# A change to a kernel

A Trainium2 kernel in raw Bass. Each change is traced through the code before it is run; then its result is given, and at the end why.

## The inputs

From the reference program:

~~~python
kernel_name = 'mk_gnn_resnorm_d1_gnn_r8_120e50'
_drawn_inputs = setup_inputs
def setup_inputs(seed: int=0):
    np.random.seed(seed)
    _w = jnp.asarray
    def _rec_inputs():
        import jax
        import jax.numpy as jnp
        _gk = jax.random.key(seed)
        x = -0.000202 + 1 * jax.random.normal(jax.random.fold_in(_gk, 1), (6250, 128), jnp.float32)
        src = jax.random.randint(jax.random.fold_in(_gk, 2), (100000,), 0, 6250, jnp.int32)
        dst = jnp.minimum((6250 * jax.random.uniform(jax.random.fold_in(_gk, 3), (100000,)) ** 2.0).astype(jnp.int32), 49999)
        _o = jnp.argsort(dst, stable=True)
        src = src[_o]
        dst = dst[_o]
        edge_attr_128 = -8.16379e-05 + 0.999858 * jax.random.normal(jax.random.fold_in(_gk, 12), (100000, 128), jnp.float32)
        return (x, src, dst, edge_attr_128)
    x, src, dst, edge_attr_128 = _rec_inputs()
    def _L0_gnn_setup():
        import jax, jax.numpy as jnp
        import numpy as np
        N, E, D = (6250, 100000, 128)
        SLOPE = 0.2
        key = jax.random.key(seed)
        ks = jax.random.split(key, 8)
        x = jax.random.normal(ks[0], (N, D), dtype=jnp.float32)
        alpha = jax.random.normal(ks[1], (E, D), dtype=jnp.float32)
        Wl = jax.random.normal(ks[2], (D, D), dtype=jnp.float32) / np.sqrt(D).astype(np.float32)
        bl = jax.random.normal(ks[3], (D,), dtype=jnp.float32) * 0.01
        Wr = jax.random.normal(ks[4], (D, D), dtype=jnp.float32) / np.sqrt(D).astype(np.float32)
        br = jax.random.normal(ks[5], (D,), dtype=jnp.float32) * 0.01
        src = jax.random.randint(ks[6], (E,), 0, N, dtype=jnp.int64)
        dst = jax.random.randint(ks[7], (E,), 0, N, dtype=jnp.int64)
        return {'x': x, 'alpha': alpha, 'Wl': Wl, 'bl': bl, 'Wr': Wr, 'br': br, 'src': src, 'dst': dst}
    _L0_gnn_all = _L0_gnn_setup()
    _L0_gnn_in = {k: v for k, v in _L0_gnn_all.items() if k in ('Wl', 'bl', 'Wr', 'br')}
    del _L0_gnn_all
    return {'x': x, 'src': src, 'dst': dst, 'edge_attr_128': edge_attr_128, 'L0_gnn_Wl': _L0_gnn_in['Wl'], 'L0_gnn_bl': _L0_gnn_in['bl'], 'L0_gnn_Wr': _L0_gnn_in['Wr'], 'L0_gnn_br': _L0_gnn_in['br']}
def setup_inputs(seed=0):
    import zlib
    import numpy as np
    out = dict(_drawn_inputs(seed))
    spreads = {}
    factors = {'L0_gnn_bl': 8.0, 'L0_gnn_br': 8.0}
    for name, (base, spread) in spreads.items():
        noise = np.random.default_rng([zlib.crc32(name.encode()), seed]).standard_normal(out[name].shape)
        drawn = base * np.exp(spread * noise) if base else spread * noise
        out[name] = jnp.asarray(drawn.astype(out[name].dtype))
    for name, factor in factors.items():
        out[name] = (out[name] * factor).astype(out[name].dtype)
    return out
~~~

## The kernel

This version passes the check below. Parts that the changes do not touch are left out, as marked.

~~~python
def build_gnn_layer(nc, x, src, dst, edge_attr, w_left, b_left, w_right, b_right, out):
    from contextlib import ExitStack
    import concourse.bass as bass
    from concourse import mybir
    f32, i32, bf16 = mybir.dt.float32, mybir.dt.int32, mybir.dt.bfloat16
    ALU = mybir.AluOpType
    ACT = mybir.ActivationFunctionType
    EngineType = mybir.EngineType
    P = 128
    N, D = x.shape
    E = src.shape[0]
    BLOCKS = -(-N // P)
    ROWS_LAST = N - (BLOCKS - 1) * P
    WIDE = 4
    CHUNKS = -(-E // (8 * P)) * 8
    SHORT = CHUNKS * P - E
    CR, SR = CHUNKS // 8, SHORT // 8
    SPLIT = SHORT * (P - 1)
    PAIRS = CHUNKS + BLOCKS - 1
    STEPS = PAIRS // WIDE
    PR = PAIRS // 8
    GE = WIDE * P
    ROW = 2 * D
    SLOTS = 10
    ATTRS = 5
    LINES = 5
    EDGES = 8
    FIRST = 6
    AHEAD = 4
    LEAD = 6
    FRONT = 16
    BIG = 1.0e38
    SLOPE = 0.2
    EPS = 1.0e-5
    TINY = 1.0e-15
    FAR = 16384.0
    CW = 2 * P + 1
    RUN = P - 1
    CH = 7
    QUAD = 4
    EARLY = 3
    MOST = 4
    QUADS = -(-BLOCKS // QUAD)
    BY_DVE = (9, 11)
    BY_ACT = tuple(q for q in range(QUADS) if q not in BY_DVE)
    ACC = (BLOCKS + WIDE - 1) * P
    SPARE = ACC
    RECIP = [STEPS - 5, STEPS - 3, STEPS - 2, STEPS - 1, STEPS - 1, STEPS, STEPS]
    READY = [(CH * (c + 1) + CHUNKS - 2) // WIDE for c in range(CH)]
# ... lines 50 to 53 left out
    rows_dram = nc.dram_tensor("gather_rows", [N, ROW], f32, kind="Internal").ap()
    chunk_dram = nc.dram_tensor("chunk_rows", [CHUNKS, CW], i32, kind="Internal").ap()
    line_dram = nc.dram_tensor("step_lines", [STEPS, 5 * GE], bf16, kind="Internal").ap()
    ctx = ExitStack()
    with ctx:
        def sb(name, shape, dt=f32):
            return ctx.enter_context(nc.sbuf_tensor(name, shape, dt))
        def pb(name, shape=(P, 512), dt=f32):
            return ctx.enter_context(nc.psum_tensor(name, list(shape), dt))
        def sem(name):
            return ctx.enter_context(nc.semaphore(name))
# ... lines 65 to 72 left out
        edge = sb("edge", [P, EDGES, GE], bf16)
        nodeT = sb("nodeT", [P, P], bf16)
        xg = sb("xg", [P, SLOTS, WIDE, ROW])
        srcT = sb("srcT", [P, PAIRS], i32)
        onehot = sb("onehot", [P, 3, WIDE, P])
        onehotT = sb("onehotT", [P, 2, WIDE * P])
        v = sb("v", [P, 2, WIDE, D])
        lift = sb("lift", [P, WIDE, D])
        B = sb("B", [P, 3, GE])
# ... lines 82 to 85 left out
        ex = sb("ex", [P, 2, 2, WIDE, D])
        step_t = sb("step_t", [P, STEPS * 4], i32)
        step_pe = sb("step_pe", [33, STEPS + 4, 8], i32)
        ident = sb("ident", [P, P])
        minus = sb("minus", [P, P])
        ones = sb("ones", [P, 1])
        ones_b = sb("ones_b", [P, 1], bf16)
        iota_n = sb("iota_n", [P, P])
        iota_p = sb("iota_p", [P, P], i32)
        node = sb("node", [P, P], bf16)
        n2 = sb("n2", [P, P])
        total = sb("total", [P, P])
        n_part = sb("n_part", [P, P])
        node_h = sb("node_h", [P, P], bf16)
        node_c = sb("node_c", [P, 1])
        eight_i = sb("eight_i", [P, 8], i32)
# ... lines 102 to 105 left out
        eps = sb("eps", [P, 1])
        tiny = sb("tiny", [P, 1])
        chunk_at = sb("chunk_at", [PR, 9], i32)
        chunk9 = sb("chunk9", [PR, 9])
        small = sb("small", [PR, 16, 8])
        small_i = sb("small_i", [PR, 4, 8], i32)
        step_f = sb("step_f", [PR, 4, 2, 4])
# ... lines 113 to 120 left out
        wT = flat(ex[:, 1, :, :, :])[:, 0:2 * D]
        attr_f, xg_f = flat(attr[:, :, :, :]), flat(xg[:, :, :, :])
        iota_i = xg_f[:, 0:PAIRS].bitcast(i32)
        iota_f = xg_f[:, 1024:1024 + PAIRS]
        hits = xg_f[0:CR, 3072:3072 + PAIRS].bitcast(bf16).rearrange("p (a k) -> p a k", a=2)
        pair_i = attr_f[0:PR, 0:8 * CW].bitcast(i32).rearrange("p (t c) -> p t c", t=8)
        dst_f = flat(ex[:, 0, :, :, :])[0:PR, :].rearrange("p (t e) -> p t e", t=8)
        dst_rows = xg_f[0:CR, 6656:7680].bitcast(i32).rearrange("p (j e) -> p j e", j=8)
        prev_dst = dst_rows[:, :, 0]
        src_f = xg_f[0:PR, 5120:6144].rearrange("p (t e) -> p t e", t=8)
        early_i = xg_f[0:PR, 6144:6144 + RUN].bitcast(i32)
        early_f = xg_f[0:PR, 6272:6272 + P]
        lines = xg_f[0:PR, 7680:7680 + 5 * GE].bitcast(bf16).rearrange("p (s h e) -> p s h e", s=2, h=5)
        diff = onehot[0:PR, 0:2, :, :].rearrange("p a i n -> p (a i) n")
# ... lines 135 to 138 left out
        ps_u, ps_qT = pb("ps_u"), pb("ps_qT")
        ps_sT = pb("ps_sT")
        ps_q = pb("ps_q")
        ps_z = pb("ps_z")
        ps_w = pb("ps_w", (P, 2, 512))
# ... lines 144 to 146 left out
        ps_right = [ps_qT[:, :], ps_q[:, :], ps_w[:, 0, :], ps_w[:, 1, :]]
        ps_wT = ps_q
        ps_count = ps_w
        ps_col = ps_w[:, 1, 400:409]
        ps_early = ps_q[:, 0:PR]
        ps_ahead = [ps_u[:, :], ps_sT[:, :], ps_w[:, 0, :], ps_w[:, 1, :]]
        ps_t = [ps_z, ps_F]
        ps_y = [(ps_u[:, :], ps_qT[:, :]), (ps_sT[:, :], ps_q[:, :]),
                (ps_z[:, :], ps_F[:, :]), (ps_w[:, 0, :], ps_w[:, 1, :])]
        c_set = sem("c_set"); c_id = sem("c_id"); c_iota = sem("c_iota"); c_done = sem("c_done"); node_ok = sem("node_ok"); p_in = sem("p_in"); none_ok = sem("none_ok")
        w_in_s = sem("w_in_s"); b_in_s = sem("b_in_s"); x_in = [sem(f"x_in{i}") for i in range(CH)]
        chunks_out = sem("chunks_out"); hits_ok = sem("hits_ok");
        col_ps = sem("col_ps"); at_ok = sem("at_ok"); pair_in = sem("pair_in"); srcf_ok = sem("srcf_ok")
        rel_ok = sem("rel_ok"); sq_ok = sem("sq_ok"); high_ok = sem("high_ok"); t_ps = sem("t_ps"); src_sb = sem("src_sb"); lines_ok = sem("lines_ok")
        lines_out = sem("lines_out"); more_out = sem("more_out"); step_ok = sem("step_ok"); step_in = sem("step_in")
        right_ps = sem("right_ps"); r_ok = sem("r_ok"); rv_ok = sem("rv_ok"); zero_ok = sem("zero_ok"); edge_set = sem("edge_set"); wT_ps = sem("wT_ps"); wT_sb = sem("wT_sb")
        xT_ps = sem("xT_ps"); xT_sb = sem("xT_sb"); h_ps = sem("h_ps"); left_ok = sem("left_ok"); bias_ok = sem("bias_ok"); edge_ok = sem("edge_ok");
        rows_out = [sem(f"rows_out{i}") for i in range(QUADS)]; dv = sem("dv"); const_ok = sem("const_ok")
        early_in = sem("early_in"); early_sb = sem("early_sb"); early_ps = sem("early_ps"); early_ok = sem("early_ok")
# ... lines 166 to 173 left out
        u_ps = sem("u_ps"); v_ok = sem("v_ok"); lift_ok = sem("lift_ok"); sT_ps = sem("sT_ps")
        F_ok = sem("F_ok"); B_ok = sem("B_ok"); z_ok = sem("z_ok"); gap_ok = sem("gap_ok"); fixed = sem("fixed"); had_ok = sem("had_ok")
        z_ps = sem("z_ps"); e_ok = sem("e_ok"); e2_ok = sem("e2_ok"); factor_ok = sem("factor_ok"); msg_ok = sem("msg_ok")
# ... lines 177 to 183 left out
        SURE = "the tables are counted on the chip from dst, whose values are nodes"
        def regs(engine, at, tops):
            loaded = nc.values_load_multi_w_load_instructions(
                at, engines=[engine], min_val=0, max_val=max(tops), skip_runtime_bounds_check_because=SURE)[1]
            return [nc.s_assert_within(a, min_val=0, max_val=b, skip_runtime_bounds_check_because=SURE)
                    for a, b in zip(loaded, tops)]
        LAST = (SPARE, BLOCKS * P, P, BLOCKS * P)
        def has(k):
            return 0 <= k < STEPS
        block = ctx.enter_context(nc.Block())
        @block.sync
        def _(sp):
            sp.dma_start(w_in[:, 0, :], w_left).then_inc(w_in_s, 16)
            sp.dma_start(w_in[:, 1, :], w_right).then_inc(w_in_s, 16)
            for c in range(CH):
                b0, b1 = c * CH, min((c + 1) * CH, BLOCKS - 1)
                if c == 1:
                    sp.wait_ge(p_in, 80)
                if c == CH - 1:
                    sp.wait_ge(c_set, 1)
                    sp.dma_start(x_all[0:ROWS_LAST, BLOCKS - 1, :], x[(BLOCKS - 1) * P:N, :])\
                        .then_inc(x_in[c], 16)
# ... lines 206 to 237 left out
            def attr_of(k):
                first = regs(EngineType.SP, step_t[0:1, 4 * k:4 * k + 4], (E - P,) * 4)
                if k >= ATTRS:
                    sp.wait_ge(v_ok, k - ATTRS + 1)
                for i in range(WIDE):
                    sp.dma_start(attr[:, k % ATTRS, i, :], edge_attr[bass.ds(first[i], P), :])\
                        .then_inc(attr_in[k % ATTRS], 16)
            def edge_of(k):
                if k >= EDGES:
                    sp.wait_ge(q_ps, k - EDGES + 1)
                    sp.wait_ge(qT_ps, k - EDGES + 1)
                if k < FIRST:
                    sp.dma_start(edge[2:6, k, :], lines[k // 2:k // 2 + 1, k % 2, 1:5, :]).then_inc(edge_in[k], 16)
                    return
                sp.dma_start(edge[2:6, k % EDGES, :], line_dram[k:k + 1, GE:5 * GE].rearrange("a (r e) -> (a r) e", r=4))\
                    .then_inc(edge_in[k % EDGES], 16)
            def line_of(k):
                if k >= LINES:
                    sp.wait_ge(B_ok, k - LINES + 1)
                sp.dma_start(line[:, k % LINES, 0:GE], line_dram[k:k + 1, 0:GE].broadcast_to([P, GE]))\
                    .then_inc(line_in[k % LINES], 16)
# ... lines 259 to 300 left out
        def _(pool):
            nc.gpsimd.memset(ident[:, :], 0.0).then_inc(c_id, 1)
            nc.gpsimd.iota(iota_i, [[1, PAIRS]], base=0, channel_multiplier=0).then_inc(c_iota, 1)
            nc.gpsimd.iota(eight_i[:, :], [[1, 8]], base=0, channel_multiplier=8).then_inc(c_iota, 1)
            pool.wait_ge(c_id, 1)
            nc.gpsimd.affine_select(out=ident[:, :], in_=ident[:, :], compare_op=ALU.not_equal, fill=1.0,
                                    base=0, pattern=[[-1, P]], channel_multiplier=1).then_inc(c_id, 1)
            nc.gpsimd.memset(x_all[:, BLOCKS - 1, :], 0.0).then_inc(c_set, 1)
            nc.gpsimd.memset(edge[:, :, :], 1.0).then_inc(edge_set, 1)
            pool.wait_ge(c_id, 2)
            n_c = [0]
            def after(ins):
                n_c[0] += 1
                ins.then_inc(c_done, 1)
                pool.wait_ge(c_done, n_c[0])
            G = nc.gpsimd
            G.tensor_scalar(minus[:, :], ident[:, :], -1.0, None, ALU.mult).then_inc(c_set, 1)
            after(G.iota(iota_p[:, :], [[1, P]], base=0, channel_multiplier=0))
            after(G.tensor_copy(iota_n[:, :], iota_p[:, :]))
            after(G.tensor_tensor(n2[:, :], iota_n[:, :], iota_n[:, :], ALU.mult))
            after(G.tensor_copy(node_h[:, :], n2[:, :]))
            after(G.tensor_tensor(n2[:, :], n2[:, :], node_h[:, :], ALU.subtract))
            after(G.tensor_scalar(total[:, :], node_h[:, :], ident[:, 0:1], None, ALU.mult))
            for j, source in ((1, n2), (2, iota_n)):
                after(G.tensor_scalar(n_part[:, :], source[:, :], ident[:, j:j + 1], None, ALU.mult))
                after(G.tensor_tensor(total[:, :], total[:, :], n_part[:, :], ALU.add))
            after(G.tensor_tensor(node_c[:, :], ident[:, 3:4], ident[:, 4:5], ALU.add))
            G.tensor_scalar(nodeT[:, :], total[:, :], node_c[:, 0:1], None, ALU.add).then_inc(node_ok, 1)
            G.tensor_scalar(node[:, :], total[:, :], node_c[:, 0:1], ident[:, 5:6], ALU.add, ALU.add).then_inc(node_ok, 1)
            pool.wait_ge(at_ok, 1)
            pool.indirect_dma_start(
                out=early_i, out_offset=None, in_=src[0:E // RUN * RUN].rearrange("(r e) -> r e", e=RUN),
                in_offset=bass.IndirectOffsetOnAxis(ap=chunk_at[:, 8:9], axis=0),
            ).then_inc(early_in, 16)
            pool.wait_ge(chunks_out, 96)
            for t in range(8):
                pool.indirect_dma_start(
                    out=pair_i[:, t, :], out_offset=None, in_=chunk_dram,
                    in_offset=bass.IndirectOffsetOnAxis(ap=chunk_at[:, t:t + 1], axis=0),
                ).then_inc(pair_in, 16)
            pool.wait_ge(early_ok, 1)
            for k in range(AHEAD):
                if k == 1:
                    pool.wait_ge(h_ps, QUADS - 2)
                if k == 2:
                    pool.wait_ge(right_ps, 3)
                if k == 3:
                    pool.wait_ge(right_ps, 6)
                for i in range(WIDE):
                    pool.indirect_dma_start(
                        out=xg[:, k, i, 0:D], out_offset=None, in_=x,
                        in_offset=bass.IndirectOffsetOnAxis(ap=srcT[:, k * WIDE + i:k * WIDE + i + 1], axis=0),
                    ).then_inc(first_in[k] if i == 0 else rows_in[k], 16)
            pool.wait_ge(src_sb, 2)
            for q in range(QUADS):
                pool.wait_ge(rows_out[q], 16)
            for k in range(AHEAD, STEPS):
                if k == 4:
                    pool.wait_ge(right_ps, 9)
                if k == 5:
                    pool.wait_ge(right_ps, QUADS)
                if k == 6:
                    pool.wait_ge(ahead_ps, 3)
                if k == 7:
                    pool.wait_ge(u_ps, 1)
                if k == 8:
                    pool.wait_ge(sT_ps, 1)
                if k == 7:
                    pool.wait_ge(lines_out, 16)
                    pool.wait_ge(more_out, 16)
                    for i in range(FIRST):
                        pool.wait_ge(edge_in[i], 16)
                lead = max(LEAD, SLOTS - 1 - k // 40)
                if k >= lead:
# ... lines 375 to 388 left out
        def _(pe):
# ... lines 390 to 394 left out
            def flip(q):
                blocks = range(q * QUAD, min((q + 1) * QUAD, BLOCKS))
                c = blocks[-1] // CH
                pe.wait_ge(x_in[c], 16 + 16 * (c == CH - 1))
                if q >= 2:
                    pe.wait_ge(xT_sb, q - 1)
                for b in blocks:
                    last = nc.tensor.transpose(ps_x[q % 2][:, (b % QUAD) * P:(b % QUAD + 1) * P],
                                               x_all[:, b, :], ident[:, :])
                last.then_inc(xT_ps, 1)
            def left(q):
                pe.wait_ge(xT_sb, q + 1)
                if q >= 2:
                    pe.wait_ge(left_ok, q - 1)
                n = min(QUAD, BLOCKS - q * QUAD)
                for i in range(n):
                    last = nc.tensor.matmul(ps_left[q % 2][:, i * D:(i + 1) * D], xT_all[:, q * QUAD + i, :],
                                            wT[:, 0:D], start=(i == 0), stop=(i == n - 1), skip_group_check=True)
                last.then_inc(h_ps, 1)
            def right_of(q):
                if q == 1:
                    pe.wait_ge(wT_sb, 1)
                    pe.wait_ge(early_ok, 1)
                if q == 3:
                    pe.wait_ge(at_ok, 1)
                if q >= 4:
                    p = q - 4
                    if p in BY_ACT:
                        pe.wait_ge(r_ok, BY_ACT.index(p) + 1)
                    else:
                        pe.wait_ge(rv_ok, BY_DVE.index(p) + 1)
                n = min(QUAD, BLOCKS - q * QUAD)
                for i in range(n):
                    last = nc.tensor.matmul(ps_right[q % 4][:, i * D:(i + 1) * D], xT_all[:, q * QUAD + i, :],
                                            wT[:, D:2 * D], start=(i == 0), stop=(i == n - 1), skip_group_check=True)
                last.then_inc(right_ps, 1)
            def across(tile, t0, bank):
                for t in range(4):
                    last = nc.tensor.transpose(bank[:, t * PR:(t + 1) * PR], tile[:, t0 + t, :], ident[0:PR, 0:PR])
                last.then_inc(t_ps, 1)
            def ahead(k):
                pe.wait_ge(first_in[k], 16)
                pe.wait_ge(rows_in[k], 16 * (WIDE - 1))
                for i in range(WIDE):
                    last = nc.tensor.transpose(ps_ahead[k][:, i * P:(i + 1) * P], xg[:, k, i, 0:D], ident[:, :])
                last.then_inc(ahead_ps, 1)
            flip(0)
            flip(1)
            pe.wait_ge(wT_sb, 1)
            for q in range(QUADS):
                left(q)
                if q == 1:
                    pe.wait_ge(hits_ok, 8)
                    for t in range(8):
                        nc.tensor.matmul(ps_col[0:PR, t:t + 1], hits[:, 1, :].rearrange("p (a t) -> p t a", t=8)[:, t, :],
                                         ones_b[0:CR, 0:1], start=(t == 0), stop=False, skip_group_check=True)
                    nc.tensor.matmul(ps_col[0:PR, 8:9], hits[:, 1, 0:PR],
                                     ones_b[0:CR, 0:1], start=False, stop=True, skip_group_check=True).then_inc(col_ps, 1)
                if q + 2 < QUADS:
                    flip(q + 2)
                if q == 5:
                    pe.wait_ge(early_sb, 2)
                    nc.tensor.transpose(ps_early, early_f, ident[0:PR, 0:PR]).then_inc(early_ps, 1)
            pe.wait_ge(xT_sb, QUADS)
            for q in range(4):
                right_of(q)
# ... lines 461 to 477 left out
            def opening(c):
                pe.wait_ge(xf_in[c], 16 + 16 * (c == CH - 1))
                if c == 0:
                    pe.wait_ge(v_ok, STEPS)
                    pe.wait_ge(ohT_ok, STEPS)
                if c == 1:
                    pe.wait_ge(z_ok, STEPS)
                    pe.wait_ge(oh_ok, STEPS)
                if c == 2:
                    pe.wait_ge(msg_ok, STEPS)
                if c == 3:
                    pe.wait_ge(kept, STEPS)
                if c >= 4:
                    pe.wait_ge(y_ok, c - 3)
                    pe.wait_ge(yv_ok, c - 3)
                for bank, b0, n in zip(ps_y[c % 4], (0, QUAD), (QUAD, CH - QUAD)):
                    nc.tensor.matmul(bank[:, 0:n * D], ident[:, :], xf[c][:, b0:b0 + n, :], start=True, stop=False)
            def products(c):
                pe.wait_ge(ratio_ok, c + 1)
                for bank, b0, n in zip(ps_y[c % 4], (0, QUAD), (QUAD, CH - QUAD)):
                    for i in range(n):
                        at = (c * CH + b0 + i) * P
                        last = nc.tensor.matmul(bank[:, i * D:(i + 1) * D], acc[:, 1, at:at + P],
                                                minus[:, :], start=False, stop=(i == n - 1))
                last.then_inc(o_ps, 1)
            places, ats = {}, {}
            def body(k):
# ... lines 505 to 536 left out
                if has(k + 3):
# ... lines 538 to 540 left out
                    if k + 3 < AHEAD:
                        pe.wait_ge(ahead_sb, k + 4)
                        for i in range(WIDE):
                            nc.tensor.matmul(ps_u[:, i * D:(i + 1) * D], xg[:, j, i, D:ROW], wT[:, 0:D],
                                             start=(i == 0), stop=False, skip_group_check=True)
                    pe.wait_ge(ohT_ok, k + 4)
                    for i in range(WIDE):
# ... lines 548 to 558 left out
                if has(k - 1):
                    if k == STEPS:
                        opening(1)
                        products(0)
                    pe.wait_ge(oh_ok, k)
                    pe.wait_ge(msg_ok, k)
                    if k >= 2:
                        pe.wait_ge(kept, k - 1)
                    for c in range(2):
                        for i in range(WIDE):
# ... lines 569 to 578 left out
                    ahead(2)
                if k == -1:
                    ahead(3)
            products(1)
            for c in range(2, CH):
                opening(c)
                products(c)
        @block.scalar
        def _(act):
# ... lines 588 to 600 left out
            def turned(q):
                n = min(QUAD, BLOCKS - q * QUAD)
                act.wait_ge(xT_ps, q + 1)
                nc.scalar.activation(xT_all[:, q * QUAD:q * QUAD + n, :],
                                     ps_x[q % 2][:, 0:n * P].rearrange("p (i n) -> p i n", i=n),
                                     ACT.Copy).then_inc(xT_sb, 1)
            def righted(q):
                n = min(QUAD, BLOCKS - q * QUAD)
                act.wait_ge(right_ps, q + 1)
                nc.scalar.activation(right[:, q * QUAD:q * QUAD + n, :],
                                     ps_right[q % 4][:, 0:n * D].rearrange("p (i d) -> p i d", i=n), ACT.Copy).then_inc(r_ok, 1)
            turned(0)
            turned(1)
            for q in range(2, QUADS):
                turned(q)
            def ahead(k):
                act.wait_ge(ahead_ps, k + 1)
                nc.scalar.activation(xg[:, k, :, D:ROW], ps_ahead[k].rearrange("p (i e) -> p i e", i=WIDE), ACT.Copy)\
                    .then_inc(ahead_sb, 1)
            def edges(k):
                act.dma_start(edge[2:6, k, :], lines[k // 2:k // 2 + 1, k % 2, 1:5, :]).then_inc(edge_in[k], 16)
# ... lines 622 to 698 left out
            def recips(c):
                cols = slice(c * CH * P, (c + 1) * CH * P)
                nc.scalar.activation(recip[:, cols], acc[:, 0, cols], ACT.Ln, bias=tiny[:, 0:1]).then_inc(log_ok, 1)
                act.wait_ge(log_ok, c + 1)
                nc.scalar.activation(recip[:, cols], recip[:, cols], ACT.Exp, scale=-1.0).then_inc(recip_ok, 1)
# ... lines 704 to 712 left out
            for k in range(-4, STEPS + 1):
# ... lines 714 to 720 left out
                    ahead(2)
                if k == -1:
                    ahead(3)
                for c in range(CH):
                    if RECIP[c] == k:
                        act.wait_ge(u_ps, min(k + 2, STEPS))
                        act.wait_ge(kept, k)
                        recips(c)
# ... lines 729 to 747 left out
        def _(dve):
            n_dv = [0]
            def chained(ins):
                n_dv[0] += 1
                ins.then_inc(dv, 1)
                dve.wait_ge(dv, n_dv[0])
            V = nc.vector
# ... lines 755 to 758 left out
            V.memset(ones_b[:, :], 1.0)
            V.memset(dst_rows[0:1, 0:1, 0:1], -1)
            V.memset(early_f[:, RUN:P], 0.0).then_inc(early_sb, 1)
            V.memset(line[:, :, GE:GE + 2], 0.0).then_inc(const_ok, 1)
            dve.wait_ge(const_ok, 1)
            dve.wait_ge(c_iota, 2)
            V.tensor_copy(eight_f[:, :], eight_i[:, :])
            chained(V.tensor_copy(iota_f, iota_i))
            def block_of(dest, i_tile, source, parts):
                chained(V.tensor_scalar(i_tile[0:parts, 0, :], source, 0, None, ALU.max))
                chained(V.tensor_scalar(i_tile[0:parts, 1, :], i_tile[0:parts, 0, :], 7, None, ALU.arith_shift_right))
                chained(V.tensor_copy(dest, i_tile[0:parts, 1, :]))
            row = lambda i: small[:, i, :]
            def left(q):
                n = min(QUAD, BLOCKS - q * QUAD)
                dve.wait_ge(h_ps, q + 1)
                if q == 0:
                    dve.wait_ge(b_in_s, 32)
                    V.tensor_tensor(both[:, 0, :], bias[:, 0, :], bias[:, 1, :], ALU.add).then_inc(bias_ok, 1)
                    dve.wait_ge(bias_ok, 1)
                V.tensor_tensor(left_all[:, q * QUAD:q * QUAD + n, :], ps_left[q % 2][:, 0:n * D].rearrange("p (i d) -> p i d", i=n),
                                both[:, :, :].broadcast_to([P, n, D]), ALU.add).then_inc(left_ok, 1)
# ... lines 781 to 783 left out
            for j in range(8):
                if j == 0:
                    V.tensor_scalar(hits[:, 0, :], iota_f[0:CR, :], small[0:CR, 1, 0:1], None, ALU.is_ge).then_inc(hits_ok, 1)
                else:
                    dve.wait_ge(hits_ok, j)
                    V.scalar_tensor_tensor(out=hits[:, j % 2, :], in0=iota_f[0:CR, :], scalar=small[0:CR, 1, j:j + 1],
                                           in1=hits[:, (j - 1) % 2, :], op0=ALU.is_ge, op1=ALU.add).then_inc(hits_ok, 1)
            left(0)
            chunk, first128, own = chunk9[:, 0:8], row(3), row(4)
            dve.wait_ge(col_ps, 1)
            chained(V.tensor_scalar(chunk9[:, :], ps_col[0:PR, :], -1.0, None, ALU.add))
            V.tensor_copy(chunk_at[:, :], chunk9[:, :]).then_inc(at_ok, 1)
            left(1)
            left(2)
            V.tensor_tensor(row(5), eight_f[0:PR, :], chunk, ALU.subtract)
# ... lines 799 to 808 left out
            for q in range(3, QUADS):
                left(q)
                if q == 5:
                    V.memset(step_pe[32:33, 0:4, 4:8], 0)
                    V.memset(step_pe[32:33, STEPS:STEPS + 4, 0:4], 0).then_inc(zero_ok, 1)
                if q == 4:
                    dve.wait_ge(early_in, 16)
                    V.tensor_copy(early_f[:, 0:RUN], early_i).then_inc(early_sb, 1)
                if q == 5:
                    dve.wait_ge(early_ps, 1)
                    V.tensor_copy(srcT[:, 0:PR], ps_early).then_inc(early_ok, 1)
            chained(V.memset(lines[:, :, 4, :], 0.0))
            V.tensor_copy(lines[:, :, 4, :].rearrange("p s (j e) -> p s j e", j=4)[:, :, :, P - 1], two(row(7))).then_inc(lines_ok, 1)
            V.memset(stats[:, :, :], 0.0).then_inc(lines_ok, 1)
            V.memset(B[:, 2, GE - 1:GE], -BIG).then_inc(edge_ok, 1)
            dve.wait_ge(pair_in, 128)
            V.tensor_copy(row(8), pair_i[:, :, P])
            V.tensor_copy(dst_f, pair_i[:, :, P + 1:CW])
# ... lines 827 to 849 left out
            def sources(h):
                dve.wait_ge(t_ps, 1 + h)
                V.tensor_copy(srcT[:, :].rearrange("e (p t) -> e p t", t=8)[:, PR // 8:PR, 4 * h:4 * h + 4],
                              ps_t[h][:, 0:4 * PR].rearrange("e (t p) -> e p t", t=4)[:, PR // 8:PR, :]).then_inc(src_sb, 1)
# ... lines 854 to 867 left out
            def ratio(c):
                cols = slice(c * CH * P, (c + 1) * CH * P)
                dve.wait_ge(near_ok, 2 * c + 2)
                V.scalar_tensor_tensor(out=acc[:, 1, cols], in0=acc[:, 0, cols], scalar=-2.0, in1=acc[:, 1, cols],
                                       op0=ALU.add, op1=ALU.mult).then_inc(ratio_ok, 1)
# ... lines 873 to 919 left out
            def shifted(c):
                dve.wait_ge(rstd_ok, c + 1)
                if c >= 2:
                    dve.wait_ge(y_ok, c - 1)
                    dve.wait_ge(yv_ok, c - 1)
                V.scalar_tensor_tensor(out=shift[:, c % 2, :], in0=mv[:, c % 2, :, 0], scalar=-1.0,
                                       in1=rstd[:, c % 2, :], op0=ALU.mult, op1=ALU.mult).then_inc(shift_ok, 1)
            def some(c):
                dve.wait_ge(shift_ok, c + 1)
                if c >= 2:
                    dve.wait_ge(out_s[c % 2], 16 * (c // 2))
                for b in range(MOST, CH):
                    last = V.tensor_scalar(y[:, c % 2, b, :], ps_y[c % 4][b // QUAD][:, (b % QUAD) * D:(b % QUAD + 1) * D],
                                           rstd[:, c % 2, b:b + 1], shift[:, c % 2, b:b + 1], ALU.mult, ALU.add)
                last.then_inc(yv_ok, 1)
# ... lines 935 to 956 left out
_OUTS = [((6250, 128), "float32")]
def kernel(x, src, dst, edge_attr_128, L0_gnn_Wl, L0_gnn_bl, L0_gnn_Wr, L0_gnn_br):
# ... lines 959 to 966 left out
    args = [nc.dram_tensor(n, a.shape, mybir.dt.from_np(a.dtype), kind="ExternalInput").ap()
            for n, a in arrays.items()]
    out = nc.dram_tensor("out", (6250, 128), mybir.dt.float32, kind="ExternalOutput").ap()
# ... lines 970 to 973 left out
~~~

## The check

Each version is built for the chip and then run in the instruction-level simulator with its race detector on. The run must end, and the outputs must be finite and agree with the reference within bounds. A version can fail by a data race, a semaphore race, a deadlock, NaN or inf, wrong values, a read of memory that it has not written, or a refusal by the build. The simulator fills memory that was never written with NaN and refuses most reads of bytes that still belong to an earlier tile.

## Change 1, to the kernel above

~~~diff
--- before.py
+++ after.py
@@ -26,7 +26,7 @@
     LINES = 5
     EDGES = 8
     FIRST = 6
-    AHEAD = 4
+    AHEAD = 6
     LEAD = 6
     FRONT = 16
     BIG = 1.0e38
@@ -95,7 +95,10 @@
         node = sb("node", [P, P], bf16)
         n2 = sb("n2", [P, P])
         total = sb("total", [P, P])
-        n_part = sb("n_part", [P, P])
+        lane_i = sb("lane_i", [P, 1], i32)
+        lane_f = sb("lane_f", [P, 1])
+        soon_t = sb("soon_t", [PR, 3])
+        soon_n = sb("soon_n", [PR, 2, 1], i32)
         node_h = sb("node_h", [P, P], bf16)
         node_c = sb("node_c", [P, 1])
         eight_i = sb("eight_i", [P, 8], i32)
@@ -106,7 +109,6 @@
         eps = sb("eps", [P, 1])
         tiny = sb("tiny", [P, 1])
         chunk_at = sb("chunk_at", [PR, 9], i32)
-        chunk9 = sb("chunk9", [PR, 9])
         small = sb("small", [PR, 16, 8])
         small_i = sb("small_i", [PR, 4, 8], i32)
         step_f = sb("step_f", [PR, 4, 2, 4])
@@ -121,13 +123,15 @@
         wT = flat(ex[:, 1, :, :, :])[:, 0:2 * D]
         attr_f, xg_f = flat(attr[:, :, :, :]), flat(xg[:, :, :, :])
         iota_i = xg_f[:, 0:PAIRS].bitcast(i32)
-        iota_f = xg_f[:, 1024:1024 + PAIRS]
-        hits = xg_f[0:CR, 3072:3072 + PAIRS].bitcast(bf16).rearrange("p (a k) -> p a k", a=2)
+        iota_f = onehotT[:, :, :].rearrange("p a n -> p (a n)")[:, 0:PAIRS]
+        hits = v[0:CR, :, :, :].rearrange("p a i d -> p (a i d)")[:, 0:PAIRS].bitcast(bf16).rearrange("p (a k) -> p a k", a=2)
         pair_i = attr_f[0:PR, 0:8 * CW].bitcast(i32).rearrange("p (t c) -> p t c", t=8)
         dst_f = flat(ex[:, 0, :, :, :])[0:PR, :].rearrange("p (t e) -> p t e", t=8)
         dst_rows = xg_f[0:CR, 6656:7680].bitcast(i32).rearrange("p (j e) -> p j e", j=8)
         prev_dst = dst_rows[:, :, 0]
         src_f = xg_f[0:PR, 5120:6144].rearrange("p (t e) -> p t e", t=8)
+        soon_i = attr_f[0:PR, 2304:2304 + P].bitcast(i32)
+        soon_hits = lift[0:PR, 0, :].bitcast(bf16)[:, 0:PR]
         early_i = xg_f[0:PR, 6144:6144 + RUN].bitcast(i32)
         early_f = xg_f[0:PR, 6272:6272 + P]
         lines = xg_f[0:PR, 7680:7680 + 5 * GE].bitcast(bf16).rearrange("p (s h e) -> p s h e", s=2, h=5)
@@ -147,13 +151,14 @@
         ps_right = [ps_qT[:, :], ps_q[:, :], ps_w[:, 0, :], ps_w[:, 1, :]]
         ps_wT = ps_q
         ps_count = ps_w
-        ps_col = ps_w[:, 1, 400:409]
+        ps_col = ps_w[:, 1, 400:408]
         ps_early = ps_q[:, 0:PR]
-        ps_ahead = [ps_u[:, :], ps_sT[:, :], ps_w[:, 0, :], ps_w[:, 1, :]]
+        ps_soon = ps_w[0:PR, 0, 0:1]
+        ps_ahead = [ps_u[:, :], ps_sT[:, :], ps_w[:, 0, :], ps_w[:, 1, :], ps_w[:, 0, :], ps_w[:, 1, :]]
         ps_t = [ps_z, ps_F]
         ps_y = [(ps_u[:, :], ps_qT[:, :]), (ps_sT[:, :], ps_q[:, :]),
                 (ps_z[:, :], ps_F[:, :]), (ps_w[:, 0, :], ps_w[:, 1, :])]
-        c_set = sem("c_set"); c_id = sem("c_id"); c_iota = sem("c_iota"); c_done = sem("c_done"); node_ok = sem("node_ok"); p_in = sem("p_in"); none_ok = sem("none_ok")
+        c_set = sem("c_set"); c_id = sem("c_id"); c_iota = sem("c_iota"); soon_in = sem("soon_in"); soon_ok = sem("soon_ok"); soon_ps = sem("soon_ps"); soon_at = sem("soon_at"); node_ok = sem("node_ok"); p_in = sem("p_in"); none_ok = sem("none_ok")
         w_in_s = sem("w_in_s"); b_in_s = sem("b_in_s"); x_in = [sem(f"x_in{i}") for i in range(CH)]
         chunks_out = sem("chunks_out"); hits_ok = sem("hits_ok");
         col_ps = sem("col_ps"); at_ok = sem("at_ok"); pair_in = sem("pair_in"); srcf_ok = sem("srcf_ok")
@@ -193,6 +198,7 @@
         block = ctx.enter_context(nc.Block())
         @block.sync
         def _(sp):
+            sp.dma_start(soon_i[1:PR, 0:P - 1], bass.AP(dst.tensor, P - 2, [[P - 1, PR - 1], [1, P - 1]])).then_inc(soon_in, 16)
             sp.dma_start(w_in[:, 0, :], w_left).then_inc(w_in_s, 16)
             sp.dma_start(w_in[:, 1, :], w_right).then_inc(w_in_s, 16)
             for c in range(CH):
@@ -301,71 +307,61 @@
         def _(pool):
             nc.gpsimd.memset(ident[:, :], 0.0).then_inc(c_id, 1)
             nc.gpsimd.iota(iota_i, [[1, PAIRS]], base=0, channel_multiplier=0).then_inc(c_iota, 1)
+            nc.gpsimd.iota(lane_i[:, :], [[1, 1]], base=0, channel_multiplier=1).then_inc(c_iota, 1)
             nc.gpsimd.iota(eight_i[:, :], [[1, 8]], base=0, channel_multiplier=8).then_inc(c_iota, 1)
             pool.wait_ge(c_id, 1)
             nc.gpsimd.affine_select(out=ident[:, :], in_=ident[:, :], compare_op=ALU.not_equal, fill=1.0,
                                     base=0, pattern=[[-1, P]], channel_multiplier=1).then_inc(c_id, 1)
+            nc.gpsimd.iota(iota_p[:, :], [[1, P]], base=0, channel_multiplier=0).then_inc(c_iota, 1)
             nc.gpsimd.memset(x_all[:, BLOCKS - 1, :], 0.0).then_inc(c_set, 1)
-            nc.gpsimd.memset(edge[:, :, :], 1.0).then_inc(edge_set, 1)
             pool.wait_ge(c_id, 2)
-            n_c = [0]
-            def after(ins):
-                n_c[0] += 1
-                ins.then_inc(c_done, 1)
-                pool.wait_ge(c_done, n_c[0])
             G = nc.gpsimd
             G.tensor_scalar(minus[:, :], ident[:, :], -1.0, None, ALU.mult).then_inc(c_set, 1)
-            after(G.iota(iota_p[:, :], [[1, P]], base=0, channel_multiplier=0))
-            after(G.tensor_copy(iota_n[:, :], iota_p[:, :]))
-            after(G.tensor_tensor(n2[:, :], iota_n[:, :], iota_n[:, :], ALU.mult))
-            after(G.tensor_copy(node_h[:, :], n2[:, :]))
-            after(G.tensor_tensor(n2[:, :], n2[:, :], node_h[:, :], ALU.subtract))
-            after(G.tensor_scalar(total[:, :], node_h[:, :], ident[:, 0:1], None, ALU.mult))
-            for j, source in ((1, n2), (2, iota_n)):
-                after(G.tensor_scalar(n_part[:, :], source[:, :], ident[:, j:j + 1], None, ALU.mult))
-                after(G.tensor_tensor(total[:, :], total[:, :], n_part[:, :], ALU.add))
-            after(G.tensor_tensor(node_c[:, :], ident[:, 3:4], ident[:, 4:5], ALU.add))
-            G.tensor_scalar(nodeT[:, :], total[:, :], node_c[:, 0:1], None, ALU.add).then_inc(node_ok, 1)
-            G.tensor_scalar(node[:, :], total[:, :], node_c[:, 0:1], ident[:, 5:6], ALU.add, ALU.add).then_inc(node_ok, 1)
-            pool.wait_ge(at_ok, 1)
+            pool.wait_ge(soon_at, 1)
             pool.indirect_dma_start(
                 out=early_i, out_offset=None, in_=src[0:E // RUN * RUN].rearrange("(r e) -> r e", e=RUN),
                 in_offset=bass.IndirectOffsetOnAxis(ap=chunk_at[:, 8:9], axis=0),
             ).then_inc(early_in, 16)
-            pool.wait_ge(chunks_out, 96)
-            for t in range(8):
-                pool.indirect_dma_start(
-                    out=pair_i[:, t, :], out_offset=None, in_=chunk_dram,
-                    in_offset=bass.IndirectOffsetOnAxis(ap=chunk_at[:, t:t + 1], axis=0),
-                ).then_inc(pair_in, 16)
+            def pairs(t0):
+                for t in range(t0, t0 + 4):
+                    pool.indirect_dma_start(
+                        out=pair_i[:, t, :], out_offset=None, in_=chunk_dram,
+                        in_offset=bass.IndirectOffsetOnAxis(ap=chunk_at[:, t:t + 1], axis=0),
+                    ).then_inc(pair_in, 16)
             pool.wait_ge(early_ok, 1)
             for k in range(AHEAD):
                 if k == 1:
+                    pool.wait_ge(xT_ps, 1)
+                if k == 2:
+                    pool.wait_ge(chunks_out, 96)
+                    pool.wait_ge(at_ok, 1)
+                    pairs(0)
+                    pool.wait_ge(h_ps, 3)
+                    pairs(4)
+                    pool.wait_ge(h_ps, 6)
+                if k == 3:
                     pool.wait_ge(h_ps, QUADS - 2)
-                if k == 2:
+                if k == 4:
                     pool.wait_ge(right_ps, 3)
-                if k == 3:
-                    pool.wait_ge(right_ps, 6)
+                if k == 5:
+                    pool.wait_ge(right_ps, 7)
+                    pool.wait_ge(t_ps, 2)
                 for i in range(WIDE):
                     pool.indirect_dma_start(
                         out=xg[:, k, i, 0:D], out_offset=None, in_=x,
                         in_offset=bass.IndirectOffsetOnAxis(ap=srcT[:, k * WIDE + i:k * WIDE + i + 1], axis=0),
                     ).then_inc(first_in[k] if i == 0 else rows_in[k], 16)
-            pool.wait_ge(src_sb, 2)
             for q in range(QUADS):
                 pool.wait_ge(rows_out[q], 16)
             for k in range(AHEAD, STEPS):
-                if k == 4:
-                    pool.wait_ge(right_ps, 9)
-                if k == 5:
+                if k == 6:
                     pool.wait_ge(right_ps, QUADS)
-                if k == 6:
+                if k == 8:
+                    pool.wait_ge(u_ps, 2)
+                if k == PR // WIDE:
+                    pool.wait_ge(src_sb, 2)
+                if k == 7:
                     pool.wait_ge(ahead_ps, 3)
-                if k == 7:
-                    pool.wait_ge(u_ps, 1)
-                if k == 8:
-                    pool.wait_ge(sT_ps, 1)
-                if k == 7:
                     pool.wait_ge(lines_out, 16)
                     pool.wait_ge(more_out, 16)
                     for i in range(FIRST):
@@ -433,28 +429,30 @@
                     last = nc.tensor.transpose(bank[:, t * PR:(t + 1) * PR], tile[:, t0 + t, :], ident[0:PR, 0:PR])
                 last.then_inc(t_ps, 1)
             def ahead(k):
+                if k >= 4:
+                    pe.wait_ge(ahead_sb, k - 1)
                 pe.wait_ge(first_in[k], 16)
                 pe.wait_ge(rows_in[k], 16 * (WIDE - 1))
                 for i in range(WIDE):
                     last = nc.tensor.transpose(ps_ahead[k][:, i * P:(i + 1) * P], xg[:, k, i, 0:D], ident[:, :])
                 last.then_inc(ahead_ps, 1)
+            pe.wait_ge(soon_ok, 1)
+            nc.tensor.matmul(ps_soon, soon_hits, ones_b[0:PR, 0:1], start=True, stop=True).then_inc(soon_ps, 1)
             flip(0)
+            pe.wait_ge(wT_sb, 1)
+            pe.wait_ge(early_sb, 2)
+            nc.tensor.transpose(ps_early, early_f, ident[0:PR, 0:PR]).then_inc(early_ps, 1)
             flip(1)
-            pe.wait_ge(wT_sb, 1)
             for q in range(QUADS):
                 left(q)
                 if q == 1:
                     pe.wait_ge(hits_ok, 8)
                     for t in range(8):
-                        nc.tensor.matmul(ps_col[0:PR, t:t + 1], hits[:, 1, :].rearrange("p (a t) -> p t a", t=8)[:, t, :],
-                                         ones_b[0:CR, 0:1], start=(t == 0), stop=False, skip_group_check=True)
-                    nc.tensor.matmul(ps_col[0:PR, 8:9], hits[:, 1, 0:PR],
-                                     ones_b[0:CR, 0:1], start=False, stop=True, skip_group_check=True).then_inc(col_ps, 1)
+                        last = nc.tensor.matmul(ps_col[0:PR, t:t + 1], hits[:, 1, :].rearrange("p (a t) -> p t a", t=8)[:, t, :],
+                                                ones_b[0:CR, 0:1], start=(t == 0), stop=(t == 7), skip_group_check=True)
+                    last.then_inc(col_ps, 1)
                 if q + 2 < QUADS:
                     flip(q + 2)
-                if q == 5:
-                    pe.wait_ge(early_sb, 2)
-                    nc.tensor.transpose(ps_early, early_f, ident[0:PR, 0:PR]).then_inc(early_ps, 1)
             pe.wait_ge(xT_sb, QUADS)
             for q in range(4):
                 right_of(q)
@@ -562,6 +560,8 @@
                         products(0)
                     pe.wait_ge(oh_ok, k)
                     pe.wait_ge(msg_ok, k)
+                    if k == 1:
+                        pe.wait_ge(ahead_sb, AHEAD)
                     if k >= 2:
                         pe.wait_ge(kept, k - 1)
                     for c in range(2):
@@ -579,6 +579,9 @@
                     ahead(2)
                 if k == -1:
                     ahead(3)
+                if k == 0:
+                    ahead(4)
+                    ahead(5)
             products(1)
             for c in range(2, CH):
                 opening(c)
@@ -721,6 +724,9 @@
                     ahead(2)
                 if k == -1:
                     ahead(3)
+                if k == 0:
+                    ahead(4)
+                    ahead(5)
                 for c in range(CH):
                     if RECIP[c] == k:
                         act.wait_ge(u_ps, min(k + 2, STEPS))
@@ -759,15 +765,27 @@
             V.memset(ones_b[:, :], 1.0)
             V.memset(dst_rows[0:1, 0:1, 0:1], -1)
             V.memset(early_f[:, RUN:P], 0.0).then_inc(early_sb, 1)
+            V.memset(soon_i[0:1, 0:1], -1)
             V.memset(line[:, :, GE:GE + 2], 0.0).then_inc(const_ok, 1)
             dve.wait_ge(const_ok, 1)
-            dve.wait_ge(c_iota, 2)
+            dve.wait_ge(c_iota, 3)
+            V.tensor_copy(lane_f[:, :], lane_i[:, :])
             V.tensor_copy(eight_f[:, :], eight_i[:, :])
-            chained(V.tensor_copy(iota_f, iota_i))
+            chained(V.tensor_copy(iota_f[:, 0:PR], iota_i[:, 0:PR]))
             def block_of(dest, i_tile, source, parts):
                 chained(V.tensor_scalar(i_tile[0:parts, 0, :], source, 0, None, ALU.max))
                 chained(V.tensor_scalar(i_tile[0:parts, 1, :], i_tile[0:parts, 0, :], 7, None, ALU.arith_shift_right))
                 chained(V.tensor_copy(dest, i_tile[0:parts, 1, :]))
+            dve.wait_ge(soon_in, 16)
+            block_of(soon_t[:, 0:1], soon_n, soon_i[:, 0:1], PR)
+            chained(V.tensor_tensor(soon_t[:, 1:2], soon_t[:, 0:1], lane_f[0:PR, :], ALU.add))
+            V.tensor_scalar(soon_hits, iota_f[0:PR, 0:PR], soon_t[:, 1:2], None, ALU.is_ge).then_inc(soon_ok, 1)
+            chained(V.tensor_copy(iota_f[:, PR:PAIRS], iota_i[:, PR:PAIRS]))
+            dve.wait_ge(soon_ps, 1)
+            chained(V.tensor_scalar(soon_t[:, 2:3], ps_soon, -1.0, None, ALU.add))
+            V.tensor_copy(chunk_at[:, 8:9], soon_t[:, 2:3]).then_inc(soon_at, 1)
+            dve.wait_ge(early_in, 16)
+            V.tensor_copy(early_f[:, 0:RUN], early_i).then_inc(early_sb, 1)
             row = lambda i: small[:, i, :]
             def left(q):
                 n = min(QUAD, BLOCKS - q * QUAD)
@@ -788,11 +806,14 @@
                     dve.wait_ge(hits_ok, j)
                     V.scalar_tensor_tensor(out=hits[:, j % 2, :], in0=iota_f[0:CR, :], scalar=small[0:CR, 1, j:j + 1],
                                            in1=hits[:, (j - 1) % 2, :], op0=ALU.is_ge, op1=ALU.add).then_inc(hits_ok, 1)
+                if j == 0:
+                    dve.wait_ge(early_ps, 1)
+                    V.tensor_copy(srcT[:, 0:PR], ps_early).then_inc(early_ok, 1)
             left(0)
-            chunk, first128, own = chunk9[:, 0:8], row(3), row(4)
+            chunk, first128, own = row(2), row(3), row(4)
             dve.wait_ge(col_ps, 1)
-            chained(V.tensor_scalar(chunk9[:, :], ps_col[0:PR, :], -1.0, None, ALU.add))
-            V.tensor_copy(chunk_at[:, :], chunk9[:, :]).then_inc(at_ok, 1)
+            chained(V.tensor_scalar(chunk, ps_col[0:PR, :], -1.0, None, ALU.add))
+            V.tensor_copy(chunk_at[:, 0:8], chunk).then_inc(at_ok, 1)
             left(1)
             left(2)
             V.tensor_tensor(row(5), eight_f[0:PR, :], chunk, ALU.subtract)
@@ -812,11 +833,25 @@
                     V.memset(step_pe[32:33, 0:4, 4:8], 0)
                     V.memset(step_pe[32:33, STEPS:STEPS + 4, 0:4], 0).then_inc(zero_ok, 1)
                 if q == 4:
-                    dve.wait_ge(early_in, 16)
-                    V.tensor_copy(early_f[:, 0:RUN], early_i).then_inc(early_sb, 1)
-                if q == 5:
-                    dve.wait_ge(early_ps, 1)
-                    V.tensor_copy(srcT[:, 0:PR], ps_early).then_inc(early_ok, 1)
+                    V.memset(edge[:, :, :], 1.0).then_inc(edge_set, 1)
+                if q == 6:
+                    dve.wait_ge(c_iota, 4)
+                    chained(V.tensor_copy(iota_n[:, :], iota_p[:, :]))
+                    chained(V.tensor_tensor(n2[:, :], iota_n[:, :], iota_n[:, :], ALU.mult))
+                if q == 7:
+                    chained(V.tensor_copy(node_h[:, :], n2[:, :]))
+                    chained(V.tensor_tensor(n2[:, :], n2[:, :], node_h[:, :], ALU.subtract))
+                if q == 8:
+                    chained(V.tensor_scalar(total[:, :], node_h[:, :], ident[:, 0:1], None, ALU.mult))
+                    chained(V.scalar_tensor_tensor(out=total[:, :], in0=n2[:, :], scalar=ident[:, 1:2], in1=total[:, :],
+                                                   op0=ALU.mult, op1=ALU.add))
+                if q == 9:
+                    chained(V.scalar_tensor_tensor(out=total[:, :], in0=iota_n[:, :], scalar=ident[:, 2:3], in1=total[:, :],
+                                                   op0=ALU.mult, op1=ALU.add))
+                    chained(V.tensor_tensor(node_c[:, :], ident[:, 3:4], ident[:, 4:5], ALU.add))
+                if q == 10:
+                    V.tensor_scalar(nodeT[:, :], total[:, :], node_c[:, 0:1], None, ALU.add).then_inc(node_ok, 1)
+                    V.tensor_scalar(node[:, :], total[:, :], node_c[:, 0:1], ident[:, 5:6], ALU.add, ALU.add).then_inc(node_ok, 1)
             chained(V.memset(lines[:, :, 4, :], 0.0))
             V.tensor_copy(lines[:, :, 4, :].rearrange("p s (j e) -> p s j e", j=4)[:, :, :, P - 1], two(row(7))).then_inc(lines_ok, 1)
             V.memset(stats[:, :, :], 0.0).then_inc(lines_ok, 1)
~~~

### Trace

1. Hunks in order.
- AHEAD 4→6.
- n_part and chunk9 go; lane_i, lane_f, soon_t and soon_n come.
- iota_f moves from xg to onehotT, and hits from xg to v. soon_i is in attr, soon_hits in lift.
- ps_col narrows to 8 columns; ps_soon is in ps_w bank 0; ps_ahead has six entries.
- c_done goes; soon_in, soon_ok, soon_ps and soon_at come.
- SP gains a dst load.
- Pool loses the node arithmetic and the edge memset; its gathers are regated.
- PE gains a soon matmul, an earlier early transpose, and ahead(4) and ahead(5). ACT gains the same two.
- DVE gains the soon chain, the edge memset and the node arithmetic; chunk becomes row(2).

2. Sizes. N=6250, so BLOCKS=49. CHUNKS=784, SHORT=352, PAIRS=832, STEPS=208, PR=104, CR=98, QUADS=13. onehotT has 2·512=1024 words, and iota_f needs 832. v has 1024 words, and hits needs 832 as 2×832 bf16. attr has 5·4·128=2560 words; pair_i ends at 8·257=2056 and soon_i is 2304 to 2432. lift row 0 holds 256 bf16, and 104 are used. All fit.

3. Is the soon index right? Early chunks are 127 long, since SPLIT=352·127, so chunk r starts at edge 127r and needs dst[127r−1]. The load starts at P−2=126 for row 1 and steps 127: row 1 gives 126, row 50 gives 6349, row 103 gives 13080. The last element read is 13206, inside 100000. Row 0 gets −1 from `V.memset(soon_i[0:1, 0:1], -1)`, which `ALU.max` with 0 turns into block 0. soon_t column 1 is block plus lane, the chunk's first pair. The matmul counts rows r with p ≥ t_r; minus one gives the chunk for pair p. Pairs below 104 cannot belong to a chunk above 103, so 104 rows suffice.

4. Are those bytes ready? The DMA writes partitions 1 to 103 and the memset partition 0, so they are disjoint. DVE waits `soon_in, 16`, and const_ok follows the memset. block_of chains three operations; the add is chained. lane_f is written before the chained iota copy, whose wait covers it. lane_i is c_iota's second increment, and DVE waits for 3. All four c_iota increments are Pool instructions in one order, so value 3 means eight_i is done and 4 means iota_p. ones_b precedes soon_ok. These reads are closed.

5. Deadlock at start? DVE raises soon_ok; PE runs soon before flip(0) and raises soon_ps; DVE raises soon_at; Pool gathers early_i; DVE copies, taking early_sb to 2. PE then needs x_in[0] and wT_sb, and transposes early_f. DVE waits early_ps only at j == 0. SP issues x_in[0] before its p_in wait. No printed cycle. PE's first waits (390 to 394) and ACT's wT copy are left out.

6. PSUM. ps_early shares ps_q with ps_wT; the transpose follows `pe.wait_ge(wT_sb, 1)`. right_of(1) overwrites ps_q only after `early_ok`. ps_soon is in bank w0; DVE read it before early_ok, and right_of(2) comes after right_of(1). ps_col is in w1 and right_of(3) waits at_ok, raised after the col read. In ps_col only t=0 starts; the Trainium skill's PSUM page says that clears the whole bank's bits, so columns 1 to 7 overwrite on first write. Correct.

7. Is xg overwritten too soon? A slot is 1024 words.
- Slot 0 held iota_i, last read by the chained copy before soon_at; gather 0 waits early_ok.
- Slots 1 and 3 lost iota_f and hits, so earlier gates `xT_ps, 1` and `h_ps, QUADS - 2` meet no printed view there.
- Slot 5 is 5120 to 6144, exactly src_f. PE's across reads it, and gather 5 waits `t_ps, 2`: both transposes finished.
- Slot 6 holds early_i, early_f and part of dst_rows. The early copies finished before early_ok, and Pool waited chunks_out 96 and at_ok.
- Slot 7 reaches lines at 7680; k == 7 keeps lines_out, more_out and the edge_in waits, and slots 8 and 9 follow.

8. Does a gather read srcT before it is written? Early fills columns 0 to 103. Step 25 uses 100 to 103; step 26 uses 104 to 107 and PR // WIDE = 26 waits src_sb 2. sources writes columns from 13·8=104, disjoint from Pool's earlier reads. Closed.

9. chunk_at. Column 8 is written before soon_at, columns 0 to 7 before at_ok. Pool reads column 8 after the first and the others after the second. DVE may write 0:8 while the early gather reads 8, different bytes. The two pairs calls make eight DMAs, so pair_in reaches 128.

10. Pool cycle? pairs(4) waits h_ps 3, gather 2 waits h_ps 6, gather 3 waits 11. Left on PE needs left_ok from DVE and xT_sb from ACT; DVE's loop waits on Pool only for c_iota 4, long raised. pair_in 128 is waited after that loop, while PE's left needs no pairs. Gather 5 needs t_ps 2, which needs the pairs already issued, and ahead(5) asks for it only in body(0).

11. ahead(4) and ahead(5). Banks w0 and w1 are reused: k=4 waits ahead_sb 3, so ACT has read entry 2; k=5 waits 4. body(1) is the first to accumulate into ps_w, and waits `ahead_sb, AHEAD`. ps_u for step 3 needs ahead_sb 4, met by ahead(3) at k=−1; step 4, in body(1), needs 5; step 5, in body(2), needs 6. ahead(4) and ahead(5) are at body(0)'s end. ACT's are at k=0, mirrored as ahead(2) is. The sizes of first_in and rows_in, the rows_in totals, and start flags depending on AHEAD, are in omitted lines.

12. Node arithmetic on DVE. Quads 6 to 10 all lie in range(3, 13). iota_n, n2, node_h, total and node_c are chained, and the two fused multiply-adds equal the old products and adds. ident is Pool's affine_select, issued before iota_p. The GPSIMD page warns that cores are not mutually ordered, but iota_p's completion joins all eight cores, and each runs its own instructions in order. node_ok still gets two increments. The last nodeT and node reads are gated in left-out lines; a DVE wait on node_ok before q=10 would hang, but none is printed.

13. Edge memset on DVE at q=4. lines is filled after the loop, so edge DMAs for steps 0 to 5 come later and edge_set keeps its single increment. SBUF operand legality holds: DVE reads ps_soon alone from PSUM, and Pool touches no PSUM. chunk in row(2) is safe unless left-out lines use that row as scratch.

14. Weighing. No printed line gives a certain fault. The riskiest new access is gather 5 over src_f, closed by `pool.wait_ge(t_ps, 2)`; next is w0 and w1 reuse, closed by the ahead_sb waits. The remaining risk is omitted aliases of v, lift or onehotT and omitted AHEAD-dependent counts. A pass is forecast.

Verdict before the run: it passes the check (chance of passing: 75 in 100).

### Result

The version failed with a data race.

~~~text
RaceCondition: Single-core race (core 0)
WRITE(ex) without proper synchronization with prior op READ(ex) which is PE instruction #273, but this WRITE is only synchronized with PE instructions through #268.
Prior Instruction I-10976 :  PE Matmult out=[dt.float32@ps_u_set+384:[[512, 128], [1, 128]]] in=[dt.float32@ex_set+1024:[[2048, 128], [1, 128]], dt.float32@xg_set+4992:[[10240, 128], [1, 128]]] start_tensor_calc=False stop_tensor_calc=False tile_size=(128, 128) tile_position=(0, 0) 
Current Instruction I-34902 : ACT Activation wait:S[z_ps]>=2 out=[dt.float32@ex_set+1024:[[2048, 128], [1, 512]]] in=[dt.float32@ps_z_set:[[512, 128], [1, 512]], 0, 1, 0] func=ActivationFunctionType.Exp  update:S[e_ok]++1
~~~

## Trying a fix

The message's write is ACT's `Exp`, waiting `z_ps` 2, on 512 words from `ex` offset 1024, likely step 1's exponential. Its prior read is PE #273; the order reaches only #268. That matmul writes `ps_u` and reads `wT[:, 0:D]`, since `wT` is `flat(ex[:, 1, :, :, :])[:, 0:2 * D]`. Its `xg` offset 4992 is 4·1024+3·256+128: slot 4, row 3, second half, so body(1) for step 4. `AHEAD = 6` set this off: with 4 the last such read was body(0). Step 5 in body(2) has the same slip. The weights must outlive step 1. Making `Exp` wait could close a cycle through left-out lines; `n2` is free after quad 8, so copy them there and use that copy for every ahead step.

~~~diff
--- before.py
+++ after.py
@@ -538,7 +538,8 @@
                     j = (k + 3) % SLOTS
                     if k + 3 < AHEAD:
+                        pe.wait_ge(node_ok, 2)
                         pe.wait_ge(ahead_sb, k + 4)
                         for i in range(WIDE):
-                            nc.tensor.matmul(ps_u[:, i * D:(i + 1) * D], xg[:, j, i, D:ROW], wT[:, 0:D],
+                            nc.tensor.matmul(ps_u[:, i * D:(i + 1) * D], xg[:, j, i, D:ROW], n2[:, :],
                                              start=(i == 0), stop=False, skip_group_check=True)
                     pe.wait_ge(ohT_ok, k + 4)
@@ -849,4 +850,5 @@
                     chained(V.scalar_tensor_tensor(out=total[:, :], in0=iota_n[:, :], scalar=ident[:, 2:3], in1=total[:, :],
                                                    op0=ALU.mult, op1=ALU.add))
+                    chained(V.tensor_copy(n2[:, :], wT[:, 0:D]))
                     chained(V.tensor_tensor(node_c[:, :], ident[:, 3:4], ident[:, 4:5], ALU.add))
                 if q == 10:
~~~

The ahead products no longer read `ex`. DVE's copy follows `h_ps`, which PE raises after waiting `wT_sb`, and its chained wait precedes both `node_ok` increments, so PE's wait for 2 covers it. Quad 10 needs only PE's earlier left products, so no cycle appears. No tile or semaphore is added. What remains is a left-out use of `n2` or another left-out place tied to the old `AHEAD`, which the first race may have hidden. Chance of passing: 77 in 100.

The patched version passed the check.

The pass confirms that the loop's reads of `wT` were the fault; the patched version was not run on a chip. It cures it: the ahead products read bytes that `Exp` does not write. It costs a DVE copy. "Quad 10 needs only PE's earlier left products" is false: quad 6 also waits `c_iota, 4`. That `n2` is free rested partly on left-out lines.

## Why change 1 failed

The deciding rule is that storage aliased onto a loop buffer holds its contents only until the loop first writes those bytes. It rests on the printed alias; the Trainium skill's architecture page calls unsynchronised concurrent access to the same memory a real hazard. Before the change, the last ahead product likely came before the PE work behind the increment that `Exp` awaited; its place is left out. On a chip, step 4 or likely step 5 could multiply by exponentials (not run).

The trace in hindsight. Step 11 left out the deciding check. It noted "step 4, in body(1), needs 5; step 5, in body(2), needs 6" and checked only `ahead_sb` and the PSUM banks. It did not take up the other operand of those products, `wT[:, 0:D]`. The alias, the shape `[P, 2, 2, WIDE, D]` of a two-deep loop buffer and the condition `k + 3 < AHEAD` are all printed. The line that issues the `Exp` is left out, but these lines showed two more loop steps reading weights from storage that the loop likely reuses.

Step 14 repeated the omission: it ranked `src_f` first, and its remaining risks named aliases of v, lift and onehotT but not `ex`. Step 7 was also incomplete: `dst_rows` reaches from 6656 to 7680, so it covers the first half of slot 7 as well; the `chunks_out, 96` and `at_ok, 1` waits ahead of those gathers leave no printed fault there. Step 9's "DVE may write 0:8 while the early gather reads 8" is false, though harmless: DVE waits `early_in, 16`, the completion of that gather, before it writes columns 0 to 7.

To carry over. When a prologue constant such as AHEAD grows, list every operand of the instructions it adds to the loop, weights included, and check that the last read of any operand aliased onto a loop buffer is ordered before the loop's first write of those bytes.
